# Gate weights loaded as rows and turned on TensorE, own terms moved to the first projection, most of tile 0's exponentials computed during projection, and neighbour and attention sums split

A Trainium2 kernel in raw Bass, reviewed for correctness before it was run.

## The reference

~~~python
import numpy as np
import jax
import jax.numpy as jnp
def _softmax(x, axis=-1):
    return jax.nn.softmax(x, axis=axis)
def _gelu(x):
    return jax.nn.gelu(x, approximate=True)
def _silu(x):
    return jax.nn.silu(x)
def _sigmoid(x):
    return jax.nn.sigmoid(x)
def _layernorm(x, axis=-1, eps=1e-05):
    m = jnp.mean(x, axis=axis, keepdims=True)
    v = jnp.var(x, axis=axis, keepdims=True)
    return (x - m) / jnp.sqrt(v + eps)
def _scatter_add(tgt, idx, src, axis=0):
    return tgt.at[idx].add(src)
def _segment_sum(src, seg, n):
    return jax.ops.segment_sum(src, seg, n)
kernel_name = 'mk_adj_resnorm_d1_adj_r2_a66e38'
def setup_inputs(seed: int=0):
    np.random.seed(seed)
    _w = jnp.asarray
    def _rec_inputs():
        import jax
        import jax.numpy as jnp
        _gk = jax.random.key(seed)
        x = -0.0005963 + 1.001 * jax.random.normal(jax.random.fold_in(_gk, 1), (2048, 256), jnp.float32)
        _w = (1.0 + jnp.arange(2048, dtype=jnp.float32)) ** (-0.5)
        _w = _w / _w.mean()
        _pij = jnp.clip(0.0078125 * _w[:, None] * _w[None, :], 0.0, 1.0)
        _a = jax.random.uniform(jax.random.fold_in(_gk, 2), (2048, 2048)) < _pij
        _af = _a.astype(jnp.float32)
        adj = _af
        return (x, adj)
    x, adj = _rec_inputs()
    def _L0_gnn_setup():
        import jax, jax.numpy as jnp
        import numpy as np
        N = 3072
        D_IN = 256
        D_OUT = 256
        DENSITY = 0.005
        key = jax.random.key(seed)
        ks = jax.random.split(key, 12)
        x = jax.random.normal(ks[0], (N, D_IN), dtype=jnp.float32)
        adj_a = (jax.random.uniform(ks[1], (N, N)) < DENSITY).astype(jnp.float32)
        adj_b = (jax.random.uniform(ks[2], (N, N)) < DENSITY).astype(jnp.float32)
        W_sa = jax.random.normal(ks[3], (D_IN, D_OUT), dtype=jnp.float32) * (1.414 / np.sqrt(D_IN + D_OUT))
        a_sa = jax.random.normal(ks[4], (1, 2 * D_OUT), dtype=jnp.float32) * (1.414 / np.sqrt(1 + 2 * D_OUT))
        stdv = 1.0 / np.sqrt(D_OUT)
        W_gcnb = jax.random.uniform(ks[5], (D_IN, D_OUT), minval=-stdv, maxval=stdv, dtype=jnp.float32)
        b_gcnb = jax.random.uniform(ks[6], (D_OUT,), minval=-stdv, maxval=stdv, dtype=jnp.float32)
        s = 1.0 / np.sqrt(2 * D_IN)
        Wa = jax.random.uniform(ks[7], (1, 2 * D_IN), minval=-s, maxval=s, dtype=jnp.float32)
        ba = jax.random.uniform(ks[8], (1,), minval=-s, maxval=s, dtype=jnp.float32)
        Wb = jax.random.uniform(ks[9], (1, 2 * D_IN), minval=-s, maxval=s, dtype=jnp.float32)
        bb = jax.random.uniform(ks[10], (1,), minval=-s, maxval=s, dtype=jnp.float32)
        return {'x': x, 'adj_a': adj_a, 'adj_b': adj_b, 'W_sa': W_sa, 'a_sa': a_sa, 'W_gcnb': W_gcnb, 'b_gcnb': b_gcnb, 'Wa': Wa, 'ba': ba, 'Wb': Wb, 'bb': bb}
    _L0_gnn_all = _L0_gnn_setup()
    _L0_gnn_in = {k: v for k, v in _L0_gnn_all.items() if k in ('W_sa', 'a_sa', 'W_gcnb', 'b_gcnb', 'Wa', 'ba', 'Wb', 'bb')}
    del _L0_gnn_all
    return {'x': x, 'adj': adj, 'L0_gnn_W_sa': _L0_gnn_in['W_sa'], 'L0_gnn_a_sa': _L0_gnn_in['a_sa'], 'L0_gnn_W_gcnb': _L0_gnn_in['W_gcnb'], 'L0_gnn_b_gcnb': _L0_gnn_in['b_gcnb'], 'L0_gnn_Wa': _L0_gnn_in['Wa'], 'L0_gnn_ba': _L0_gnn_in['ba'], 'L0_gnn_Wb': _L0_gnn_in['Wb'], 'L0_gnn_bb': _L0_gnn_in['bb']}
def reference(x, adj, L0_gnn_W_sa, L0_gnn_a_sa, L0_gnn_W_gcnb, L0_gnn_b_gcnb, L0_gnn_Wa, L0_gnn_ba, L0_gnn_Wb, L0_gnn_bb):
    import jax
    import jax.numpy as jnp
    def _L0_gnn_ref(x, adj_a, adj_b, W_sa, a_sa, W_gcnb, b_gcnb, Wa, ba, Wb, bb):
        import jax, jax.numpy as jnp
        import numpy as np
        N = 3072
        D_IN = 256
        D_OUT = 256
        DENSITY = 0.005
        type_sum_a = adj_a @ x
        type_sum_b = adj_b @ x
        attn_a = jax.nn.sigmoid(jnp.concatenate([type_sum_a, x], axis=1) @ Wa.T + ba)
        attn_b = jax.nn.sigmoid(jnp.concatenate([type_sum_b, x], axis=1) @ Wb.T + bb)
        h = x @ W_sa
        Hd = h.shape[1]
        s_left = h @ a_sa[0, :Hd]
        s_right = h @ a_sa[0, Hd:]
        scores = s_left[:, None] + s_right[None, :]
        e = jnp.where(adj_a != 0, jnp.exp(-jax.nn.leaky_relu(scores, 0.01)), 0.0)
        attn = e / (jnp.sum(e, axis=1, keepdims=True) + 1e-05)
        x_a = attn @ h
        x_b = adj_b @ (x @ W_gcnb) + b_gcnb
        return jax.nn.sigmoid(attn_a * x_a + attn_b * x_b)
    x = _layernorm(x + _L0_gnn_ref(x, adj, adj, L0_gnn_W_sa, L0_gnn_a_sa, L0_gnn_W_gcnb, L0_gnn_b_gcnb, L0_gnn_Wa, L0_gnn_ba, L0_gnn_Wb, L0_gnn_bb), axis=-1)
    return x
_drawn_inputs = setup_inputs
def setup_inputs(seed=0):
    import zlib
    import numpy as np
    out = dict(_drawn_inputs(seed))
    spreads = {}
    factors = {'L0_gnn_a_sa': 3.375, 'L0_gnn_b_gcnb': 8.0, 'L0_gnn_Wa': 3.152}
    for name, (base, spread) in spreads.items():
        noise = np.random.default_rng([zlib.crc32(name.encode()), seed]).standard_normal(out[name].shape)
        drawn = base * np.exp(spread * noise) if base else spread * noise
        out[name] = jnp.asarray(drawn.astype(out[name].dtype))
    for name, factor in factors.items():
        out[name] = (out[name] * factor).astype(out[name].dtype)
    return out
~~~

## The kernel before

This version passed the check below.

~~~python
import concourse.bass as bass
from concourse import mybir
from contextlib import ExitStack
def gated_two_relation_gnn_kernel(
    nc: bass.Bass,
    x: bass.AP,
    adj: bass.AP,
    W_sa: bass.AP,
    a_sa: bass.AP,
    W_g: bass.AP,
    b_g: bass.AP,
    Wa: bass.AP,
    ba: bass.AP,
    Wb: bass.AP,
    bb: bass.AP,
    out: bass.AP,
):
    fp32 = mybir.dt.float32
    f32r = mybir.dt.float32r
    u8 = mybir.dt.uint8
    ALU = mybir.AluOpType
    ACT = mybir.ActivationFunctionType
    AX = mybir.AxisListType
    P = 128
    N, D = x.shape
    NT = N // P
    NC = D // P
    PACK = 4
    NB = NT // PACK
    EW = D + 2
    MW = D + 2
    GW = D + 4
    SLOPE = 0.01
    EPS_DEN, EPS_LN = 1e-05, 1e-05
    x_v = x.rearrange("(b p q) d -> p b (q d)", b=NB, q=PACK)
    adj_v = adj.rearrange("(b p q) j -> b q p j", b=NB, q=PACK)
    out_v = out.rearrange("(b p q) d -> b q p d", b=NB, q=PACK)
    ctx = ExitStack()
    with ctx:
        def sb(name, shape, dt=fp32):
            return ctx.enter_context(nc.sbuf_tensor(name, shape, dt))
        def pb(name):
            return ctx.enter_context(nc.psum_tensor(name, [P, 512], fp32))
        def sem(name):
            return ctx.enter_context(nc.semaphore(name))
        xs = sb("xs", [P, NT, D])
        wsa = sb("wsa", [P, NC, EW])
        wg = sb("wg", [P, NC, GW])
        a_bc = sb("a_bc", [P, 2, D])
        bg_bc = sb("bg_bc", [P, D])
        gate_bias = sb("gate_bias", [P, 2])
        adj_in = sb("adj_in", [P, 2, N])
        ident = sb("ident", [P, P])
        ones = sb("ones", [P, P])
        eps = sb("eps", [P, 1])
        minus_half = sb("minus_half", [P, 1])
        x_slot = sb("x_slot", [P, 2, D])
        xT = sb("xT", [P, 2, NC, P])
        hD = sb("hD", [P, NT, EW])
        xw_hi = sb("xw_hi", [P, NT, MW], f32r)
        xw_lo = sb("xw_lo", [P, NT, MW], f32r)
        s_rl = sb("s_rl", [P, NT, 2])
        dc = sb("dc", [P, NT, 2])
        gate_own = sb("gate_own", [P, NT, 2])
        wprod = sb("wprod", [P, 2 * NC, D])
        sl_sq = sb("sl_sq", [P, 2, P])
        sl_bc = sb("sl_bc", [P, NT, P])
        mask8 = sb("mask8", [P, 2, N], u8)
        maskT = sb("maskT", [P, 2, NT, P], f32r)
        su = sb("su", [P, NT, P])
        sg = sb("sg", [P, NT, P])
        eT = sb("eT", [P, 2, NT, P])
        gz = sb("gz", [P, 2])
        gt = sb("gt", [P, 2])
        gate = sb("gate", [P, 2])
        den = sb("den", [P, 1])
        rden = sb("rden", [P, 1])
        coef = sb("coef", [P, 1])
        xb_bias = sb("xb_bias", [P, D])
        xb_gated = sb("xb_gated", [P, D])
        mix = sb("mix", [P, D])
        tmix = sb("tmix", [P, D])
        res = sb("res", [P, D])
        stats = sb("stats", [P, 6])
        mean_var = sb("mean_var", [P, 2])
        var_eps = sb("var_eps", [P, 1])
        rstd = sb("rstd", [P, 1])
        y = sb("y", [P, 2, D])
        pT = [pb("pT0"), pb("pT1")]
        pE = [pb("pE0"), pb("pE1")]
        pM = [pb("pM0"), pb("pM1")]
        pS = [pb("pS0"), pb("pS1")]
        x_in = [sem(f"x_in{b}") for b in range(NB)]
        w_in = sem("w_in")
        small_in = sem("small_in")
        adj_arrived = [sem("adj_arrived0"), sem("adj_arrived1")]
        zeros_set = sem("zeros_set")
        const = sem("const")
        wprod_done = sem("wprod_done")
        wcol_done = sem("wcol_done")
        x_slot_full = sem("x_slot_full")
        xT_made = sem("xT_made")
        xT_copied = sem("xT_copied")
        proj_done = sem("proj_done")
        dc_done = sem("dc_done")
        hi_done = sem("hi_done")
        sq_done = sem("sq_done")
        pE_read = sem("pE_read")
        pM_read = sem("pM_read")
        hD_col_done = sem("hD_col_done")
        slT_made = sem("slT_made")
        sl_bc_done = sem("sl_bc_done")
        encoded = sem("encoded")
        maskT_made = sem("maskT_made")
        decoded = sem("decoded")
        su_done = sem("su_done")
        sg_done = sem("sg_done")
        eT_done = sem("eT_done")
        sums_done = sem("sums_done")
        gz_done = sem("gz_done")
        gt_done = sem("gt_done")
        gate_done = sem("gate_done")
        den_done = sem("den_done")
        rden_done = sem("rden_done")
        coef_done = sem("coef_done")
        xb_bias_done = sem("xb_bias_done")
        xb_gated_done = sem("xb_gated_done")
        mix_done = sem("mix_done")
        tmix_done = sem("tmix_done")
        res_done = sem("res_done")
        stats_done = sem("stats_done")
        var_done = sem("var_done")
        var_eps_done = sem("var_eps_done")
        rstd_done = sem("rstd_done")
        y_done = sem("y_done")
        y_out = [sem("y_out0"), sem("y_out1")]
        block = ctx.enter_context(nc.Block())
        def steps(eng, first, last, body):
            pairs = (last - first) // 2
            if pairs > 1:
                with eng.Fori(0, pairs) as r:
                    for t in (first, first + 1):
                        body(r * 2 + t, t % 2, r + t // 2)
            else:
                for t in range(first, first + 2 * pairs):
                    body(t, t % 2, t // 2)
            if (last - first) % 2:
                body(last - 1, (last - 1) % 2, (last - 1) // 2)
        def from_tile(t, n):
            return not isinstance(t, int) or t >= n
        @block.sync
        def _(sp):
            for b in range(NB):
                sp.dma_start(xs[:, PACK * b:PACK * (b + 1), :].rearrange("p q d -> p (q d)"),
                             x_v[:, b, :]).then_inc(x_in[b], 16)
            def load(b, q):
                sp.dma_start(adj_in[:, q % 2, :], adj_v[b, q]).then_inc(adj_arrived[q % 2], 16)
            def store(b, q):
                sp.wait_ge(y_done, b * PACK + (q + 1))
                sp.dma_start(out_v[b, q], y[:, q % 2, :]).then_inc(y_out[q % 2], 16)
            load(0, 0)
            load(0, 1)
            for q in range(2, PACK):
                sp.wait_ge(encoded, q - 1)
                load(0, q)
            with sp.Fori(0, NB - 1) as b:
                for q in range(PACK):
                    sp.wait_ge(encoded, b * PACK + (q + PACK - 1))
                    load(b + 1, q)
                    store(b, q)
            for q in range(PACK):
                store(NB - 1, q)
            for slot in range(2):
                sp.wait_ge(y_out[slot], 16 * (NT // 2))
        @block.gpsimd
        def _(pool):
            nc.gpsimd.memset(ident[:], 0.0).then_inc(zeros_set, 1)
            pool.wait_ge(zeros_set, 1)
            nc.gpsimd.affine_select(out=ident[:], in_=ident[:], compare_op=ALU.not_equal, fill=1.0,
                                    base=0, pattern=[[-1, P]], channel_multiplier=1).then_inc(const, 1)
            nc.gpsimd.memset(ones[:], 1.0).then_inc(const, 1)
            nc.gpsimd.memset(eps[:], EPS_LN).then_inc(const, 1)
            nc.gpsimd.memset(minus_half[:], -0.5).then_inc(const, 1)
            nc.gpsimd.memset(hD[:, :, D + 1], 0.0).then_inc(const, 1)
            def fill_slot(k, slot, _):
                if from_tile(k, 2):
                    pool.wait_ge(xT_made, k - 1)
                nc.gpsimd.tensor_copy(x_slot[:, slot, :], xs[:, k, :]).then_inc(x_slot_full, 1)
            for b in range(NB):
                pool.wait_ge(x_in[b], 16)
                if b == 0:
                    fill_slot(0, 0, 0)
                    fill_slot(1, 1, 0)
                    steps(pool, 2, PACK, fill_slot)
                else:
                    steps(pool, PACK * b, PACK * (b + 1), fill_slot)
            def inverse_deviation(t, *_):
                pool.wait_ge(var_done, t + 1)
                nc.gpsimd.tensor_tensor(var_eps[:], mean_var[:, 1:2], eps[:], ALU.add).then_inc(var_eps_done, 1)
                pool.wait_ge(var_eps_done, t + 1)
                nc.gpsimd.tensor_tensor(rstd[:], var_eps[:], minus_half[:], ALU.pow).then_inc(rstd_done, 1)
            pool.wait_ge(const, 5)
            steps(pool, 0, NT, inverse_deviation)
        @block.scalar
        def _(act):
            act.dma_start(wsa[:, :, 0:D], W_sa.rearrange("(c p) n -> p c n", p=P)).then_inc(w_in, 16)
            act.dma_start(a_bc[:].rearrange("p s n -> p (s n)"), a_sa.to_broadcast([P, 2 * D])).then_inc(w_in, 16)
            act.dma_start(wg[:, :, 0:D], W_g.rearrange("(c p) n -> p c n", p=P)).then_inc(w_in, 16)
            with nc.allow_non_contiguous_dma(reason="columns of 128 weights"):
                for n, w in enumerate((Wa, Wb)):
                    for half in range(2):
                        col = D + 2 * half + n
                        act.dma_start(wg[:, :, col], w[0, half * D:(half + 1) * D].rearrange("(c p) -> p c", p=P)
                                      ).then_inc(w_in, 16)
            act.dma_start(bg_bc[:], b_g.rearrange("(o n) -> o n", o=1).to_broadcast([P, D])).then_inc(small_in, 16)
            act.dma_start(gate_bias[:, 0:1], ba.rearrange("(o n) -> o n", o=1).to_broadcast([P, 1])).then_inc(small_in, 16)
            act.dma_start(gate_bias[:, 1:2], bb.rearrange("(o n) -> o n", o=1).to_broadcast([P, 1])).then_inc(small_in, 16)
            def projected(k, slot, _):
                act.wait_ge(proj_done, k + 1)
                nc.scalar.activation(dc[:, k, :], pE[slot][:, D:D + 2], ACT.Exp, scale=-SLOPE).then_inc(dc_done, 1)
                nc.scalar.activation(xw_hi[:, k, :], pM[slot][:, 0:MW], ACT.Copy).then_inc(hi_done, 1)
            def keep_sl(k, slot, _):
                act.wait_ge(slT_made, k + 1)
                nc.scalar.activation(sl_bc[:, k, :], pS[slot][:, 0:P], ACT.Copy).then_inc(sl_bc_done, 1)
            def projected_and_keep(k, slot, half):
                projected(k, slot, half)
                keep_sl(k - 1, 1 - slot, half)
            projected(0, 0, 0)
            steps(act, 1, NT, projected_and_keep)
            keep_sl(NT - 1, 1, 0)
            def decode(t, slot):
                act.wait_ge(maskT_made, t + 1)
                if from_tile(t, 2):
                    act.wait_ge(sums_done, t - 1)
                nc.scalar.activation(
                    maskT[:, slot].rearrange("p (b q) i -> p b q i", q=PACK),
                    pT[slot][:, :].bitcast(u8).rearrange("p (b i q) -> p b q i", b=NB, q=PACK),
                    ACT.Copy, bias=-1.0).then_inc(decoded, 1)
            def exponentials(t):
                act.wait_ge(su_done, t + 1)
                if from_tile(t, 1):
                    act.wait_ge(eT_done, t)
                nc.scalar.activation(sg[:].rearrange("p k i -> p (k i)"), su[:].rearrange("p k i -> p (k i)"),
                                     ACT.Exp, scale=SLOPE - 1.0).then_inc(sg_done, 1)
            def gates(t):
                act.wait_ge(gz_done, t + 1)
                nc.scalar.activation(gt[:], gz[:], ACT.Tanh, scale=0.5).then_inc(gt_done, 1)
            def squash(t):
                act.wait_ge(mix_done, t + 1)
                nc.scalar.activation(tmix[:], mix[:], ACT.Tanh, scale=0.5).then_inc(tmix_done, 1)
            decode(0, 0)
            exponentials(0)
            decode(1, 1)
            exponentials(1)
            def beside_sums(t, slot, _):
                decode(t + 1, 1 - slot)
                gates(t - 1)
                exponentials(t + 1)
                squash(t - 1)
            steps(act, 1, NT - 1, beside_sums)
            for t in (NT - 2, NT - 1):
                gates(t)
                squash(t)
        @block.vector
        def _(dve):
            dve.wait_ge(w_in, 16 * 7)
            n = 0
            for c in range(NC):
                for side, col in ((1, D), (0, D + 1)):
                    nc.vector.tensor_tensor(wprod[:, n, :], wsa[:, c, 0:D], a_bc[:, side, :], ALU.mult).then_inc(wprod_done, 1)
                    n += 1
                    dve.wait_ge(wprod_done, n)
                    nc.vector.reduce_sum(wsa[:, c, col:col + 1], wprod[:, n - 1, :], axis=AX.X).then_inc(wcol_done, 1)
            def copy_xT(k, slot):
                dve.wait_ge(xT_made, k + 1)
                if from_tile(k, 2):
                    dve.wait_ge(proj_done, k - 1)
                nc.vector.tensor_copy(xT[:, slot].rearrange("p c i -> p (c i)"), pT[slot][:, 0:D]).then_inc(xT_copied, 1)
            def projected(k, slot):
                dve.wait_ge(dc_done, k + 1)
                if from_tile(k, 2):
                    dve.wait_ge(slT_made, k - 1)
                nc.vector.tensor_scalar(sl_sq[:, slot, :], ones[:], pE[slot][:, D + 1:D + 2], None,
                                        ALU.mult).then_inc(sq_done, 1)
                nc.vector.tensor_scalar(hD[:, k, 0:D], pE[slot][:, 0:D], dc[:, k, 0:1], None, ALU.mult)
                nc.vector.tensor_copy(s_rl[:, k, :], pE[slot][:, D:D + 2]).then_inc(pE_read, 1)
                dve.wait_ge(hi_done, k + 1)
                nc.vector.tensor_tensor(xw_lo[:, k, :], pM[slot][:, 0:MW], xw_hi[:, k, :].bitcast(fp32), ALU.subtract)
                nc.vector.tensor_tensor(gate_own[:, k, :], pM[slot][:, MW:GW], gate_bias[:], ALU.add).then_inc(pM_read, 1)
            def copy_and_projected(k, slot, _):
                copy_xT(k + 1, 1 - slot)
                projected(k, slot)
            def encode(t, slot, half):
                dve.wait_ge(adj_arrived[slot], half * 16 + 16)
                if from_tile(t, 2):
                    dve.wait_ge(maskT_made, t - 1)
                nc.vector.tensor_scalar(mask8[:, slot, :], adj_in[:, slot, :], 0.0, 1.0,
                                        ALU.not_equal, ALU.add).then_inc(encoded, 1)
            dve.wait_ge(const, 5)
            dve.wait_ge(small_in, 48)
            copy_xT(0, 0)
            copy_and_projected(0, 0, 0)
            copy_and_projected(1, 1, 0)
            steps(dve, 2, NT // 2, copy_and_projected)
            encode(0, 0, 0)
            steps(dve, NT // 2, NT - 1, copy_and_projected)
            encode(1, 1, 0)
            projected(NT - 1, 1)
            nc.vector.tensor_copy(hD[:, :, D], dc[:, :, 0]).then_inc(hD_col_done, 1)
            dve.wait_ge(pE_read, NT)
            dve.wait_ge(pM_read, NT)
            dve.wait_ge(sl_bc_done, NT)
            def add_s(t):
                if from_tile(t, 1):
                    dve.wait_ge(sg_done, t)
                nc.vector.tensor_tensor(su[:], sl_bc[:, t, :].unsqueeze(1).to_broadcast([P, NT, P]),
                                        s_rl[:, :, 0].unsqueeze(2).to_broadcast([P, NT, P]), ALU.add).then_inc(su_done, 1)
            def weigh(t, slot):
                dve.wait_ge(sg_done, t + 1)
                dve.wait_ge(decoded, t + 1)
                if from_tile(t, 2):
                    dve.wait_ge(sums_done, t - 1)
                flat = "p k i -> p (k i)"
                nc.vector.scalar_tensor_tensor(eT[:, slot].rearrange(flat), sg[:].rearrange(flat), 1.0,
                                               maskT[:, slot].bitcast(fp32).rearrange(flat),
                                               ALU.min, ALU.mult).then_inc(eT_done, 1)
            def gate_logits(t, slot):
                dve.wait_ge(sums_done, t + 1)
                nc.vector.tensor_tensor(gz[:], pM[slot][:, D:D + 2], gate_own[:, t, :], ALU.add).then_inc(gz_done, 1)
                nc.vector.tensor_scalar(den[:], pE[slot][:, D:D + 1], dc[:, t, 1:2], EPS_DEN,
                                        ALU.mult, ALU.add).then_inc(den_done, 1)
                dve.wait_ge(den_done, t + 1)
                nc.vector.reciprocal(rden[:], den[:]).then_inc(rden_done, 1)
            def mix_sums(t, slot):
                dve.wait_ge(gt_done, t + 1)
                nc.vector.tensor_scalar(gate[:], gt[:], 0.5, 0.5, ALU.mult, ALU.add).then_inc(gate_done, 1)
                dve.wait_ge(gate_done, t + 1)
                dve.wait_ge(rden_done, t + 1)
                nc.vector.tensor_scalar(coef[:], gate[:, 0:1], dc[:, t, 1:2], rden[:, 0:1],
                                        ALU.mult, ALU.mult).then_inc(coef_done, 1)
                nc.vector.tensor_scalar(xb_bias[:], bg_bc[:], gate[:, 1:2], None, ALU.mult).then_inc(xb_bias_done, 1)
                dve.wait_ge(xb_bias_done, t + 1)
                nc.vector.scalar_tensor_tensor(xb_gated[:], pM[slot][:, 0:D], gate[:, 1:2], xb_bias[:],
                                               ALU.mult, ALU.add).then_inc(xb_gated_done, 1)
                dve.wait_ge(coef_done, t + 1)
                dve.wait_ge(xb_gated_done, t + 1)
                nc.vector.scalar_tensor_tensor(mix[:], pE[slot][:, 0:D], coef[:, 0:1], xb_gated[:],
                                               ALU.mult, ALU.add).then_inc(mix_done, 1)
            def residual(t):
                dve.wait_ge(tmix_done, t + 1)
                nc.vector.scalar_tensor_tensor(res[:], tmix[:], 0.5, xs[:, t, :], ALU.mult, ALU.add).then_inc(res_done, 1)
                dve.wait_ge(res_done, t + 1)
                nc.vector.bn_stats(stats[:], res[:]).then_inc(stats_done, 1)
            def variance(t):
                nc.vector.bn_aggr(mean_var[:], stats[:]).then_inc(var_done, 1)
            def normalise(t, slot, half):
                dve.wait_ge(rstd_done, t + 1)
                if from_tile(t, 2):
                    dve.wait_ge(y_out[slot], half * 16)
                nc.vector.tensor_scalar(y[:, slot, :], res[:], mean_var[:, 0:1], rstd[:, 0:1],
                                        ALU.subtract, ALU.mult).then_inc(y_done, 1)
            add_s(0)
            weigh(0, 0)
            add_s(1)
            encode(2, 0, 1)
            weigh(1, 1)
            def beside_sums(t, slot, half):
                add_s(t + 1)
                if from_tile(t, 2):
                    normalise(t - 2, slot, half - 1)
                gate_logits(t - 1, 1 - slot)
                mix_sums(t - 1, 1 - slot)
                if not isinstance(t, int) or t + 2 < NT:
                    encode(t + 2, slot, half + 1)
                residual(t - 1)
                dve.wait_ge(stats_done, t)
                weigh(t + 1, 1 - slot)
                variance(t - 1)
            for t in (1, 2, 3):
                beside_sums(t, t % 2, t // 2)
            steps(dve, 4, NT - 2, beside_sums)
            beside_sums(NT - 2, 0, NT // 2 - 1)
            normalise(NT - 3, 1, NT // 2 - 2)
            for t in (NT - 2, NT - 1):
                gate_logits(t, t % 2)
                mix_sums(t, t % 2)
                residual(t)
                dve.wait_ge(stats_done, t + 1)
                variance(t)
                normalise(t, t % 2, t // 2)
        @block.tensor
        def _(pe):
            def transpose_x(k, slot):
                pe.wait_ge(x_slot_full, k + 1)
                if from_tile(k, 2):
                    pe.wait_ge(xT_copied, k - 1)
                for c in range(NC):
                    last = nc.tensor.transpose(pT[slot][:, c * P:(c + 1) * P], x_slot[:, slot, c * P:(c + 1) * P], ident[:])
                last.then_inc(xT_made, 1)
            def project(k, slot):
                pe.wait_ge(xT_copied, k + 1)
                if from_tile(k, 2):
                    pe.wait_ge(pE_read, k - 1)
                    pe.wait_ge(pM_read, k - 1)
                for c in range(NC):
                    nc.tensor.matmul(pE[slot][:, 0:EW], xT[:, slot, c, :], wsa[:, c, :], start=c == 0, stop=c == NC - 1)
                for c in range(NC):
                    last = nc.tensor.matmul(pM[slot][:, 0:GW], xT[:, slot, c, :], wg[:, c, :],
                                            start=c == 0, stop=c == NC - 1)
                last.then_inc(proj_done, 1)
            def transpose_sl(k, slot):
                pe.wait_ge(sq_done, k + 1)
                if from_tile(k, 2):
                    pe.wait_ge(sl_bc_done, k - 1)
                nc.tensor.transpose(pS[slot][:, 0:P], sl_sq[:, slot, :], ident[:]).then_inc(slT_made, 1)
            def all_three(k, slot, _):
                transpose_x(k + 1, 1 - slot)
                project(k, slot)
                transpose_sl(k - 1, 1 - slot)
            pe.wait_ge(const, 5)
            transpose_x(0, 0)
            transpose_x(1, 1)
            pe.wait_ge(w_in, 16 * 7)
            pe.wait_ge(wcol_done, 2 * NC)
            project(0, 0)
            all_three(1, 1, 0)
            all_three(2, 0, 1)
            steps(pe, 3, NT - 1, all_three)
            project(NT - 1, 1)
            transpose_sl(NT - 2, 0)
            transpose_sl(NT - 1, 1)
            def transpose_mask(t, slot):
                pe.wait_ge(encoded, t + 1)
                if from_tile(t, 2):
                    pe.wait_ge(decoded, t - 1)
                words = mask8[:, slot, :].bitcast(fp32)
                for b in range(NB):
                    last = nc.tensor.transpose(pT[slot][:, b * P:(b + 1) * P], words[:, b * P:(b + 1) * P], ident[:])
                last.then_inc(maskT_made, 1)
            def sums(t, slot):
                pe.wait_ge(decoded, t + 1)
                pe.wait_ge(eT_done, t + 1)
                if from_tile(t, 2):
                    pe.wait_ge(mix_done, t - 1)
                for k in range(NT):
                    ends = dict(start=k == 0, stop=k == NT - 1)
                    nc.tensor.matmul(pE[slot][:, 0:EW], eT[:, slot, k, :], hD[:, k, :], **ends)
                    nc.tensor.matmul(pM[slot][:, 0:MW], maskT[:, slot, k, :], xw_hi[:, k, :], start=k == 0, stop=False)
                    last = nc.tensor.matmul(pM[slot][:, 0:MW], maskT[:, slot, k, :], xw_lo[:, k, :],
                                            start=False, stop=k == NT - 1)
                last.then_inc(sums_done, 1)
            pe.wait_ge(xT_copied, NT)
            transpose_mask(0, 0)
            transpose_mask(1, 1)
            pe.wait_ge(hD_col_done, 1)
            pe.wait_ge(hi_done, NT)
            pe.wait_ge(pM_read, NT)
            sums(0, 0)
            def transposes_and_sums(t, slot, _):
                transpose_mask(t + 1, 1 - slot)
                sums(t, slot)
            steps(pe, 1, NT - 1, transposes_and_sums)
            sums(NT - 1, 1)
_INS = ['x', 'adj', 'L0_gnn_W_sa', 'L0_gnn_a_sa', 'L0_gnn_W_gcnb', 'L0_gnn_b_gcnb', 'L0_gnn_Wa', 'L0_gnn_ba',
        'L0_gnn_Wb', 'L0_gnn_bb']
_OUT_SHAPE, _OUT_DTYPE = (2048, 256), 'float32'
def kernel(**inputs):
    import numpy as _np
    import concourse.bacc as _bacc
    from concourse import mybir as _mybir
    from concourse.bass_utils import run_bass_kernel_spmd as _run
    nc = _bacc.Bacc("TRN2", target_bir_lowering=False, num_devices=1)
    arrays, args = {}, []
    for name in _INS:
        a = _np.ascontiguousarray(inputs[name])
        arrays[f"in_{name}_dram"] = a
        args.append(nc.dram_tensor(f"in_{name}_dram", a.shape, _mybir.dt.from_np(a.dtype), kind="ExternalInput").ap())
    args.append(nc.dram_tensor("out_dram", _OUT_SHAPE, _mybir.dt.from_np(_np.dtype(_OUT_DTYPE)),
                               kind="ExternalOutput").ap())
    gated_two_relation_gnn_kernel(nc, *args)
    r = _run(nc, [arrays], core_ids=[0])
    return r.results[0]["out_dram"]
~~~

## The change

The change replaces the scattered column loads of the gate weights by two row loads and a small matmul with the identity, and puts the gates' own-node terms beside the scores in `wsa`. Most of tile 0's exponentials are computed while the projections still run, using a per-partition exponent bias `sr_neg`. The aggregation is split into `neighbour_sums` and `attention_sums`, so gate work can begin before the attention sum ends. One `pS` bank is given up for `pU`, which holds the turned gate columns and later the even mask transposes.

~~~diff
--- before.py
+++ after.py
@@ -26,11 +26,11 @@
     NT = N // P
     NC = D // P
     PACK = 4
     NB = NT // PACK
-    EW = D + 2
+    EW = D + 1
     MW = D + 2
-    GW = D + 4
+    HW = D + 4
     SLOPE = 0.01
     EPS_DEN, EPS_LN = 1e-05, 1e-05
     x_v = x.rearrange("(b p q) d -> p b (q d)", b=NB, q=PACK)
     adj_v = adj.rearrange("(b p q) j -> b q p j", b=NB, q=PACK)
@@ -43,10 +43,11 @@
             return ctx.enter_context(nc.psum_tensor(name, [P, 512], fp32))
         def sem(name):
             return ctx.enter_context(nc.semaphore(name))
         xs = sb("xs", [P, NT, D])
-        wsa = sb("wsa", [P, NC, EW])
-        wg = sb("wg", [P, NC, GW])
+        wsa = sb("wsa", [P, NC, HW])
+        wg = sb("wg", [P, NC, MW])
+        gate_rows = sb("gate_rows", [4, D])
         a_bc = sb("a_bc", [P, 2, D])
         bg_bc = sb("bg_bc", [P, D])
         gate_bias = sb("gate_bias", [P, 2])
         adj_in = sb("adj_in", [P, 2, N])
@@ -55,14 +56,14 @@
         eps = sb("eps", [P, 1])
         minus_half = sb("minus_half", [P, 1])
         x_slot = sb("x_slot", [P, 2, D])
         xT = sb("xT", [P, 2, NC, P])
-        hD = sb("hD", [P, NT, EW])
+        hD = sb("hD", [P, NT, EW + 1])
         xw_hi = sb("xw_hi", [P, NT, MW], f32r)
         xw_lo = sb("xw_lo", [P, NT, MW], f32r)
-        s_rl = sb("s_rl", [P, NT, 2])
-        dc = sb("dc", [P, NT, 2])
+        s_own = sb("s_own", [P, NT, 4])
         gate_own = sb("gate_own", [P, NT, 2])
+        sr_neg = sb("sr_neg", [P, NT, 1])
         wprod = sb("wprod", [P, 2 * NC, D])
         sl_sq = sb("sl_sq", [P, 2, P])
         sl_bc = sb("sl_bc", [P, NT, P])
         mask8 = sb("mask8", [P, 2, N], u8)
@@ -88,10 +89,13 @@
         y = sb("y", [P, 2, D])
         pT = [pb("pT0"), pb("pT1")]
         pE = [pb("pE0"), pb("pE1")]
         pM = [pb("pM0"), pb("pM1")]
-        pS = [pb("pS0"), pb("pS1")]
+        pS = pb("pS")
+        pU = pb("pU")
+        pMask = [pU, pT[1]]
         x_in = [sem(f"x_in{b}") for b in range(NB)]
+        rows_in = sem("rows_in")
         w_in = sem("w_in")
         small_in = sem("small_in")
         adj_arrived = [sem("adj_arrived0"), sem("adj_arrived1")]
         zeros_set = sem("zeros_set")
@@ -101,23 +105,29 @@
         x_slot_full = sem("x_slot_full")
         xT_made = sem("xT_made")
         xT_copied = sem("xT_copied")
         proj_done = sem("proj_done")
+        gate_cols_made = sem("gate_cols_made")
+        gate_cols_copied = sem("gate_cols_copied")
         dc_done = sem("dc_done")
+        sr_neg_done = sem("sr_neg_done")
+        gate_own_done = sem("gate_own_done")
         hi_done = sem("hi_done")
         sq_done = sem("sq_done")
         pE_read = sem("pE_read")
         pM_read = sem("pM_read")
-        hD_col_done = sem("hD_col_done")
         slT_made = sem("slT_made")
         sl_bc_done = sem("sl_bc_done")
         encoded = sem("encoded")
         maskT_made = sem("maskT_made")
         decoded = sem("decoded")
         su_done = sem("su_done")
         sg_done = sem("sg_done")
+        sg0_done = sem("sg0_done")
+        eT0_done = sem("eT0_done")
         eT_done = sem("eT_done")
-        sums_done = sem("sums_done")
+        nbr_done = sem("nbr_done")
+        att_done = sem("att_done")
         gz_done = sem("gz_done")
         gt_done = sem("gt_done")
         gate_done = sem("gate_done")
         den_done = sem("den_done")
@@ -180,9 +190,8 @@
                                     base=0, pattern=[[-1, P]], channel_multiplier=1).then_inc(const, 1)
             nc.gpsimd.memset(ones[:], 1.0).then_inc(const, 1)
             nc.gpsimd.memset(eps[:], EPS_LN).then_inc(const, 1)
             nc.gpsimd.memset(minus_half[:], -0.5).then_inc(const, 1)
-            nc.gpsimd.memset(hD[:, :, D + 1], 0.0).then_inc(const, 1)
             def fill_slot(k, slot, _):
                 if from_tile(k, 2):
                     pool.wait_ge(xT_made, k - 1)
                 nc.gpsimd.tensor_copy(x_slot[:, slot, :], xs[:, k, :]).then_inc(x_slot_full, 1)
@@ -198,60 +207,72 @@
                 pool.wait_ge(var_done, t + 1)
                 nc.gpsimd.tensor_tensor(var_eps[:], mean_var[:, 1:2], eps[:], ALU.add).then_inc(var_eps_done, 1)
                 pool.wait_ge(var_eps_done, t + 1)
                 nc.gpsimd.tensor_tensor(rstd[:], var_eps[:], minus_half[:], ALU.pow).then_inc(rstd_done, 1)
-            pool.wait_ge(const, 5)
+            pool.wait_ge(const, 4)
             steps(pool, 0, NT, inverse_deviation)
         @block.scalar
         def _(act):
+            for n, w in enumerate((Wa, Wb)):
+                act.dma_start(gate_rows[n:n + 3:2, :], w.rearrange("o (s n) -> (o s) n", s=2)).then_inc(rows_in, 16)
             act.dma_start(wsa[:, :, 0:D], W_sa.rearrange("(c p) n -> p c n", p=P)).then_inc(w_in, 16)
             act.dma_start(a_bc[:].rearrange("p s n -> p (s n)"), a_sa.to_broadcast([P, 2 * D])).then_inc(w_in, 16)
             act.dma_start(wg[:, :, 0:D], W_g.rearrange("(c p) n -> p c n", p=P)).then_inc(w_in, 16)
-            with nc.allow_non_contiguous_dma(reason="columns of 128 weights"):
-                for n, w in enumerate((Wa, Wb)):
-                    for half in range(2):
-                        col = D + 2 * half + n
-                        act.dma_start(wg[:, :, col], w[0, half * D:(half + 1) * D].rearrange("(c p) -> p c", p=P)
-                                      ).then_inc(w_in, 16)
             act.dma_start(bg_bc[:], b_g.rearrange("(o n) -> o n", o=1).to_broadcast([P, D])).then_inc(small_in, 16)
             act.dma_start(gate_bias[:, 0:1], ba.rearrange("(o n) -> o n", o=1).to_broadcast([P, 1])).then_inc(small_in, 16)
             act.dma_start(gate_bias[:, 1:2], bb.rearrange("(o n) -> o n", o=1).to_broadcast([P, 1])).then_inc(small_in, 16)
-            def projected(k, slot, _):
+            act.wait_ge(gate_cols_made, 1)
+            cols = pU[:, 0:4 * NC].rearrange("p (c n) -> p c n", c=NC)
+            nc.scalar.activation(wg[:, :, D:D + 2], cols[:, :, 0:2], ACT.Copy).then_inc(gate_cols_copied, 1)
+            nc.scalar.activation(wsa[:, :, D + 2:D + 4], cols[:, :, 2:4], ACT.Copy).then_inc(gate_cols_copied, 1)
+            def projected(k, slot):
                 act.wait_ge(proj_done, k + 1)
-                nc.scalar.activation(dc[:, k, :], pE[slot][:, D:D + 2], ACT.Exp, scale=-SLOPE).then_inc(dc_done, 1)
+                nc.scalar.activation(hD[:, k, D:D + 2], pE[slot][:, D:D + 2], ACT.Exp, scale=-SLOPE).then_inc(dc_done, 1)
                 nc.scalar.activation(xw_hi[:, k, :], pM[slot][:, 0:MW], ACT.Copy).then_inc(hi_done, 1)
-            def keep_sl(k, slot, _):
+            def keep_sl(k):
                 act.wait_ge(slT_made, k + 1)
-                nc.scalar.activation(sl_bc[:, k, :], pS[slot][:, 0:P], ACT.Copy).then_inc(sl_bc_done, 1)
-            def projected_and_keep(k, slot, half):
-                projected(k, slot, half)
-                keep_sl(k - 1, 1 - slot, half)
-            projected(0, 0, 0)
-            steps(act, 1, NT, projected_and_keep)
-            keep_sl(NT - 1, 1, 0)
+                nc.scalar.activation(sl_bc[:, k, :], pS[:, 0:P], ACT.Copy).then_inc(sl_bc_done, 1)
+            def exponentials_0(k):
+                act.wait_ge(sr_neg_done, k + 1)
+                nc.scalar.activation(sg[:, k, :], sl_bc[:, 0, :], ACT.Exp, bias=sr_neg[:, k, :],
+                                     scale=SLOPE - 1.0).then_inc(sg0_done, 1)
+            def projected_and_last(k, slot, _):
+                projected(k, slot)
+                keep_sl(k - 1)
+                exponentials_0(k - 1)
             def decode(t, slot):
                 act.wait_ge(maskT_made, t + 1)
                 if from_tile(t, 2):
-                    act.wait_ge(sums_done, t - 1)
+                    act.wait_ge(att_done, t - 1)
                 nc.scalar.activation(
                     maskT[:, slot].rearrange("p (b q) i -> p b q i", q=PACK),
-                    pT[slot][:, :].bitcast(u8).rearrange("p (b i q) -> p b q i", b=NB, q=PACK),
+                    pMask[slot][:, :].bitcast(u8).rearrange("p (b i q) -> p b q i", b=NB, q=PACK),
                     ACT.Copy, bias=-1.0).then_inc(decoded, 1)
             def exponentials(t):
-                act.wait_ge(su_done, t + 1)
-                if from_tile(t, 1):
-                    act.wait_ge(eT_done, t)
+                act.wait_ge(su_done, t)
+                if from_tile(t, 2):
+                    act.wait_ge(eT_done, t - 1)
+                else:
+                    act.wait_ge(eT0_done, NB)
                 nc.scalar.activation(sg[:].rearrange("p k i -> p (k i)"), su[:].rearrange("p k i -> p (k i)"),
                                      ACT.Exp, scale=SLOPE - 1.0).then_inc(sg_done, 1)
             def gates(t):
                 act.wait_ge(gz_done, t + 1)
                 nc.scalar.activation(gt[:], gz[:], ACT.Tanh, scale=0.5).then_inc(gt_done, 1)
             def squash(t):
                 act.wait_ge(mix_done, t + 1)
                 nc.scalar.activation(tmix[:], mix[:], ACT.Tanh, scale=0.5).then_inc(tmix_done, 1)
+            projected(0, 0)
+            projected(1, 1)
+            keep_sl(0)
+            act.wait_ge(sl_bc_done, 1)
+            exponentials_0(0)
+            steps(act, 2, NT // 2, projected_and_last)
             decode(0, 0)
-            exponentials(0)
+            steps(act, NT // 2, NT, projected_and_last)
+            exponentials_0(NT - 1)
             decode(1, 1)
+            keep_sl(NT - 1)
             exponentials(1)
             def beside_sums(t, slot, _):
                 decode(t + 1, 1 - slot)
                 gates(t - 1)
@@ -262,9 +283,9 @@
                 gates(t)
                 squash(t)
         @block.vector
         def _(dve):
-            dve.wait_ge(w_in, 16 * 7)
+            dve.wait_ge(w_in, 32)
             n = 0
             for c in range(NC):
                 for side, col in ((1, D), (0, D + 1)):
                     nc.vector.tensor_tensor(wprod[:, n, :], wsa[:, c, 0:D], a_bc[:, side, :], ALU.mult).then_inc(wprod_done, 1)
@@ -281,13 +302,15 @@
                 if from_tile(k, 2):
                     dve.wait_ge(slT_made, k - 1)
                 nc.vector.tensor_scalar(sl_sq[:, slot, :], ones[:], pE[slot][:, D + 1:D + 2], None,
                                         ALU.mult).then_inc(sq_done, 1)
-                nc.vector.tensor_scalar(hD[:, k, 0:D], pE[slot][:, 0:D], dc[:, k, 0:1], None, ALU.mult)
-                nc.vector.tensor_copy(s_rl[:, k, :], pE[slot][:, D:D + 2]).then_inc(pE_read, 1)
+                nc.vector.tensor_scalar(sr_neg[:, k, :], pE[slot][:, D:D + 1], SLOPE - 1.0, None,
+                                        ALU.mult).then_inc(sr_neg_done, 1)
+                nc.vector.tensor_scalar(hD[:, k, 0:D], pE[slot][:, 0:D], hD[:, k, D:D + 1], None, ALU.mult)
+                nc.vector.tensor_copy(s_own[:, k, :], pE[slot][:, D:HW]).then_inc(pE_read, 1)
                 dve.wait_ge(hi_done, k + 1)
-                nc.vector.tensor_tensor(xw_lo[:, k, :], pM[slot][:, 0:MW], xw_hi[:, k, :].bitcast(fp32), ALU.subtract)
-                nc.vector.tensor_tensor(gate_own[:, k, :], pM[slot][:, MW:GW], gate_bias[:], ALU.add).then_inc(pM_read, 1)
+                nc.vector.tensor_tensor(xw_lo[:, k, :], pM[slot][:, 0:MW], xw_hi[:, k, :].bitcast(fp32),
+                                        ALU.subtract).then_inc(pM_read, 1)
             def copy_and_projected(k, slot, _):
                 copy_xT(k + 1, 1 - slot)
                 projected(k, slot)
             def encode(t, slot, half):
@@ -295,56 +318,65 @@
                 if from_tile(t, 2):
                     dve.wait_ge(maskT_made, t - 1)
                 nc.vector.tensor_scalar(mask8[:, slot, :], adj_in[:, slot, :], 0.0, 1.0,
                                         ALU.not_equal, ALU.add).then_inc(encoded, 1)
-            dve.wait_ge(const, 5)
+            dve.wait_ge(const, 4)
             dve.wait_ge(small_in, 48)
             copy_xT(0, 0)
             copy_and_projected(0, 0, 0)
             copy_and_projected(1, 1, 0)
-            steps(dve, 2, NT // 2, copy_and_projected)
+            steps(dve, 2, NT // 2 - 2, copy_and_projected)
             encode(0, 0, 0)
-            steps(dve, NT // 2, NT - 1, copy_and_projected)
+            steps(dve, NT // 2 - 2, NT - 1, copy_and_projected)
             encode(1, 1, 0)
             projected(NT - 1, 1)
-            nc.vector.tensor_copy(hD[:, :, D], dc[:, :, 0]).then_inc(hD_col_done, 1)
+            dve.wait_ge(decoded, 1)
+            for b in range(NB):
+                dve.wait_ge(sg0_done, PACK * (b + 1))
+                part = slice(PACK * b, PACK * (b + 1))
+                last = nc.vector.scalar_tensor_tensor(
+                    eT[:, 0, part].rearrange("p k i -> p (k i)"), sg[:, part].rearrange("p k i -> p (k i)"), 1.0,
+                    maskT[:, 0, part].bitcast(fp32).rearrange("p k i -> p (k i)"), ALU.min, ALU.mult)
+                last.then_inc(eT0_done, 1)
             dve.wait_ge(pE_read, NT)
-            dve.wait_ge(pM_read, NT)
-            dve.wait_ge(sl_bc_done, NT)
+            nc.vector.tensor_tensor(gate_own[:], s_own[:, :, 2:4],
+                                    gate_bias[:].unsqueeze(1).to_broadcast([P, NT, 2]), ALU.add).then_inc(gate_own_done, 1)
             def add_s(t):
-                if from_tile(t, 1):
-                    dve.wait_ge(sg_done, t)
+                dve.wait_ge(sl_bc_done, t + 1)
+                if from_tile(t, 2):
+                    dve.wait_ge(sg_done, t - 1)
                 nc.vector.tensor_tensor(su[:], sl_bc[:, t, :].unsqueeze(1).to_broadcast([P, NT, P]),
-                                        s_rl[:, :, 0].unsqueeze(2).to_broadcast([P, NT, P]), ALU.add).then_inc(su_done, 1)
+                                        s_own[:, :, 0].unsqueeze(2).to_broadcast([P, NT, P]), ALU.add).then_inc(su_done, 1)
             def weigh(t, slot):
-                dve.wait_ge(sg_done, t + 1)
+                dve.wait_ge(sg_done, t)
                 dve.wait_ge(decoded, t + 1)
                 if from_tile(t, 2):
-                    dve.wait_ge(sums_done, t - 1)
+                    dve.wait_ge(att_done, t - 1)
                 flat = "p k i -> p (k i)"
                 nc.vector.scalar_tensor_tensor(eT[:, slot].rearrange(flat), sg[:].rearrange(flat), 1.0,
                                                maskT[:, slot].bitcast(fp32).rearrange(flat),
                                                ALU.min, ALU.mult).then_inc(eT_done, 1)
             def gate_logits(t, slot):
-                dve.wait_ge(sums_done, t + 1)
+                dve.wait_ge(nbr_done, t + 1)
                 nc.vector.tensor_tensor(gz[:], pM[slot][:, D:D + 2], gate_own[:, t, :], ALU.add).then_inc(gz_done, 1)
-                nc.vector.tensor_scalar(den[:], pE[slot][:, D:D + 1], dc[:, t, 1:2], EPS_DEN,
-                                        ALU.mult, ALU.add).then_inc(den_done, 1)
-                dve.wait_ge(den_done, t + 1)
-                nc.vector.reciprocal(rden[:], den[:]).then_inc(rden_done, 1)
-            def mix_sums(t, slot):
+            def gated_neighbours(t, slot):
                 dve.wait_ge(gt_done, t + 1)
                 nc.vector.tensor_scalar(gate[:], gt[:], 0.5, 0.5, ALU.mult, ALU.add).then_inc(gate_done, 1)
                 dve.wait_ge(gate_done, t + 1)
-                dve.wait_ge(rden_done, t + 1)
-                nc.vector.tensor_scalar(coef[:], gate[:, 0:1], dc[:, t, 1:2], rden[:, 0:1],
-                                        ALU.mult, ALU.mult).then_inc(coef_done, 1)
                 nc.vector.tensor_scalar(xb_bias[:], bg_bc[:], gate[:, 1:2], None, ALU.mult).then_inc(xb_bias_done, 1)
                 dve.wait_ge(xb_bias_done, t + 1)
                 nc.vector.scalar_tensor_tensor(xb_gated[:], pM[slot][:, 0:D], gate[:, 1:2], xb_bias[:],
                                                ALU.mult, ALU.add).then_inc(xb_gated_done, 1)
+            def mix_sums(t, slot):
+                dve.wait_ge(att_done, t + 1)
+                nc.vector.tensor_scalar(den[:], pE[slot][:, D:D + 1], hD[:, t, D + 1:D + 2], EPS_DEN,
+                                        ALU.mult, ALU.add).then_inc(den_done, 1)
+                dve.wait_ge(den_done, t + 1)
+                nc.vector.reciprocal(rden[:], den[:]).then_inc(rden_done, 1)
+                dve.wait_ge(rden_done, t + 1)
+                nc.vector.tensor_scalar(coef[:], gate[:, 0:1], hD[:, t, D + 1:D + 2], rden[:, 0:1],
+                                        ALU.mult, ALU.mult).then_inc(coef_done, 1)
                 dve.wait_ge(coef_done, t + 1)
-                dve.wait_ge(xb_gated_done, t + 1)
                 nc.vector.scalar_tensor_tensor(mix[:], pE[slot][:, 0:D], coef[:, 0:1], xb_gated[:],
                                                ALU.mult, ALU.add).then_inc(mix_done, 1)
             def residual(t):
                 dve.wait_ge(tmix_done, t + 1)
@@ -358,18 +390,18 @@
                 if from_tile(t, 2):
                     dve.wait_ge(y_out[slot], half * 16)
                 nc.vector.tensor_scalar(y[:, slot, :], res[:], mean_var[:, 0:1], rstd[:, 0:1],
                                         ALU.subtract, ALU.mult).then_inc(y_done, 1)
-            add_s(0)
-            weigh(0, 0)
             add_s(1)
             encode(2, 0, 1)
+            dve.wait_ge(gate_own_done, 1)
             weigh(1, 1)
             def beside_sums(t, slot, half):
                 add_s(t + 1)
+                gate_logits(t - 1, 1 - slot)
                 if from_tile(t, 2):
                     normalise(t - 2, slot, half - 1)
-                gate_logits(t - 1, 1 - slot)
+                gated_neighbours(t - 1, 1 - slot)
                 mix_sums(t - 1, 1 - slot)
                 if not isinstance(t, int) or t + 2 < NT:
                     encode(t + 2, slot, half + 1)
                 residual(t - 1)
@@ -382,8 +414,9 @@
             beside_sums(NT - 2, 0, NT // 2 - 1)
             normalise(NT - 3, 1, NT // 2 - 2)
             for t in (NT - 2, NT - 1):
                 gate_logits(t, t % 2)
+                gated_neighbours(t, t % 2)
                 mix_sums(t, t % 2)
                 residual(t)
                 dve.wait_ge(stats_done, t + 1)
                 variance(t)
@@ -402,66 +435,86 @@
                 if from_tile(k, 2):
                     pe.wait_ge(pE_read, k - 1)
                     pe.wait_ge(pM_read, k - 1)
                 for c in range(NC):
-                    nc.tensor.matmul(pE[slot][:, 0:EW], xT[:, slot, c, :], wsa[:, c, :], start=c == 0, stop=c == NC - 1)
+                    nc.tensor.matmul(pE[slot][:, 0:HW], xT[:, slot, c, :], wsa[:, c, :], start=c == 0, stop=c == NC - 1)
                 for c in range(NC):
-                    last = nc.tensor.matmul(pM[slot][:, 0:GW], xT[:, slot, c, :], wg[:, c, :],
+                    last = nc.tensor.matmul(pM[slot][:, 0:MW], xT[:, slot, c, :], wg[:, c, :],
                                             start=c == 0, stop=c == NC - 1)
                 last.then_inc(proj_done, 1)
             def transpose_sl(k, slot):
                 pe.wait_ge(sq_done, k + 1)
-                if from_tile(k, 2):
-                    pe.wait_ge(sl_bc_done, k - 1)
-                nc.tensor.transpose(pS[slot][:, 0:P], sl_sq[:, slot, :], ident[:]).then_inc(slT_made, 1)
+                if from_tile(k, 1):
+                    pe.wait_ge(sl_bc_done, k)
+                nc.tensor.transpose(pS[:, 0:P], sl_sq[:, slot, :], ident[:]).then_inc(slT_made, 1)
             def all_three(k, slot, _):
                 transpose_x(k + 1, 1 - slot)
                 project(k, slot)
                 transpose_sl(k - 1, 1 - slot)
-            pe.wait_ge(const, 5)
-            transpose_x(0, 0)
-            transpose_x(1, 1)
-            pe.wait_ge(w_in, 16 * 7)
-            pe.wait_ge(wcol_done, 2 * NC)
-            project(0, 0)
-            all_three(1, 1, 0)
-            all_three(2, 0, 1)
-            steps(pe, 3, NT - 1, all_three)
-            project(NT - 1, 1)
-            transpose_sl(NT - 2, 0)
-            transpose_sl(NT - 1, 1)
             def transpose_mask(t, slot):
                 pe.wait_ge(encoded, t + 1)
                 if from_tile(t, 2):
                     pe.wait_ge(decoded, t - 1)
                 words = mask8[:, slot, :].bitcast(fp32)
                 for b in range(NB):
-                    last = nc.tensor.transpose(pT[slot][:, b * P:(b + 1) * P], words[:, b * P:(b + 1) * P], ident[:])
+                    last = nc.tensor.transpose(pMask[slot][:, b * P:(b + 1) * P], words[:, b * P:(b + 1) * P], ident[:])
                 last.then_inc(maskT_made, 1)
-            def sums(t, slot):
+            def neighbour_sums(t, slot):
                 pe.wait_ge(decoded, t + 1)
-                pe.wait_ge(eT_done, t + 1)
-                if from_tile(t, 2):
-                    pe.wait_ge(mix_done, t - 1)
+                if from_tile(t, 2):
+                    pe.wait_ge(xb_gated_done, t - 1)
                 for k in range(NT):
-                    ends = dict(start=k == 0, stop=k == NT - 1)
-                    nc.tensor.matmul(pE[slot][:, 0:EW], eT[:, slot, k, :], hD[:, k, :], **ends)
+                    if isinstance(t, int) and t == 0 and k == NT - 1:
+                        pe.wait_ge(hi_done, NT)
+                        pe.wait_ge(pM_read, NT)
                     nc.tensor.matmul(pM[slot][:, 0:MW], maskT[:, slot, k, :], xw_hi[:, k, :], start=k == 0, stop=False)
                     last = nc.tensor.matmul(pM[slot][:, 0:MW], maskT[:, slot, k, :], xw_lo[:, k, :],
                                             start=False, stop=k == NT - 1)
-                last.then_inc(sums_done, 1)
+                last.then_inc(nbr_done, 1)
+            def attention_sums(t, slot):
+                if from_tile(t, 1):
+                    pe.wait_ge(eT_done, t)
+                if from_tile(t, 2):
+                    pe.wait_ge(mix_done, t - 1)
+                for k in range(NT):
+                    if isinstance(t, int) and t == 0 and k % PACK == 0:
+                        pe.wait_ge(eT0_done, k // PACK + 1)
+                    last = nc.tensor.matmul(pE[slot][:, 0:EW], eT[:, slot, k, :], hD[:, k, 0:EW],
+                                            start=k == 0, stop=k == NT - 1)
+                last.then_inc(att_done, 1)
+            def beside_copies(t, slot, _):
+                transpose_mask(t + 1, 1 - slot)
+                neighbour_sums(t, slot)
+                attention_sums(t, slot)
+            pe.wait_ge(const, 4)
+            pe.wait_ge(rows_in, 32)
+            for c in range(NC):
+                last = nc.tensor.matmul(pU[:, 4 * c:4 * c + 4], gate_rows[0:4, c * P:(c + 1) * P], ident[0:4, 0:4],
+                                        start=True, stop=True)
+            last.then_inc(gate_cols_made, 1)
+            transpose_x(0, 0)
+            transpose_x(1, 1)
+            pe.wait_ge(w_in, 48)
+            pe.wait_ge(wcol_done, 2 * NC)
+            pe.wait_ge(gate_cols_copied, 2)
+            project(0, 0)
+            all_three(1, 1, 0)
+            steps(pe, 2, NT // 2, all_three)
+            transpose_mask(0, 0)
+            steps(pe, NT // 2, NT - 1, all_three)
+            project(NT - 1, 1)
             pe.wait_ge(xT_copied, NT)
-            transpose_mask(0, 0)
             transpose_mask(1, 1)
-            pe.wait_ge(hD_col_done, 1)
-            pe.wait_ge(hi_done, NT)
-            pe.wait_ge(pM_read, NT)
-            sums(0, 0)
-            def transposes_and_sums(t, slot, _):
-                transpose_mask(t + 1, 1 - slot)
-                sums(t, slot)
-            steps(pe, 1, NT - 1, transposes_and_sums)
-            sums(NT - 1, 1)
+            transpose_sl(NT - 2, 0)
+            pe.wait_ge(pE_read, NT - 1)
+            pe.wait_ge(pM_read, NT - 1)
+            neighbour_sums(0, 0)
+            transpose_sl(NT - 1, 1)
+            attention_sums(0, 0)
+            beside_copies(1, 1, 0)
+            steps(pe, 2, NT - 1, beside_copies)
+            neighbour_sums(NT - 1, 1)
+            attention_sums(NT - 1, 1)
 _INS = ['x', 'adj', 'L0_gnn_W_sa', 'L0_gnn_a_sa', 'L0_gnn_W_gcnb', 'L0_gnn_b_gcnb', 'L0_gnn_Wa', 'L0_gnn_ba',
         'L0_gnn_Wb', 'L0_gnn_bb']
 _OUT_SHAPE, _OUT_DTYPE = (2048, 256), 'float32'
 def kernel(**inputs):
~~~

## The check

The check is the build for the chip, then a run in the instruction-level simulator with its race detector on. The run must end, and the outputs must be finite and agree with the reference within bounds. The ways it can end:

A. it passes
B. a data race: two accesses to the same memory (SBUF, PSUM or DRAM) that nothing orders, a PSUM bank conflict among them
C. a semaphore race: a wait that different increments can meet, or an increment or clear that is not ordered with a wait and can change what the wait sees
D. deadlock or hang: instructions wait on each other for ever, whether the build finds the cycle, the simulator stops, or the run times out
E. NaN or inf turns up in an output or on the way
F. wrong values: finite, but they differ from the reference by more than the check allows
G. a read of memory that was never written or still holds another tile's data, or an access out of bounds
H. the build refuses the kernel: no space, an operand or instruction that the hardware rules do not allow, or a check of the builder such as low-precision accumulation
I. the chip stops the program with an error

## The review, before the run

**Weight loads and `w_in` (least trusted).** ACT issues three DMAs back to back, into `wsa`, `a_bc` and `wg`, each with `.then_inc(w_in, 16)`. The total is 48.
- PE waits for all of it: `pe.wait_ge(w_in, 48)`.
- DVE now has `dve.wait_ge(w_in, 32)`, then multiplies `wsa[:, c, 0:D]` by `a_bc`. It means "the first two have landed".
- Nothing holds the `wg` load back until that wait has passed, so its increments count too. 16 from `wsa` plus 16 from `wg` gives 32 with `a_bc` still in flight. With per-engine increments, 12 + 10 + 10 also gives 32.
- The Trainium skill's "DMA: Bandwidth & Descriptors" page says completion is not FIFO per issuing engine. It also says that DMAs in flight on one semaphore can fill each other's count. Issue order on the ACT queue therefore does not close this.
- The old wait was `16 * 7`, the full total. The other DMA waits are safe: `x_in[b]` is one semaphore per load, `rows_in` 32 and `small_in` 48 are full totals, and `adj_arrived` and `y_out` are per slot with the next transfer gated by the consumer.

**Gate columns.** `gate_rows[n:n+3:2, :]` fills rows 0,2 and 1,3, giving Wa-sum, Wb-sum, Wa-own, Wb-own. The K=4 matmul puts these in `pU[:, 4c:4c+4]`. Columns 0:2 go to `wg`, 2:4 to `wsa`. PE waits `gate_cols_copied` 2 before projecting and before reusing `pU`. Safe.

**PSUM.** pT, pE and pM take two banks each, pS and pU one each: eight.
- `pS`: `transpose_sl(k)` waits `sl_bc_done >= k`. Safe.
- `pMask`: `pT[1]` is reused after `xT_copied >= 16`; later reuse waits `decoded >= t-1`. Safe.
- `pM[0]` and `pE[0]` for tile 0 wait `pE_read` and `pM_read` 15, which is projection 14. The k=15 step waits `hi_done` and `pM_read` 16, which also frees `pE[1]` and `pM[1]`, since DVE reads pE before pM.
- Later tiles wait `xb_gated_done >= t-1` and `mix_done >= t-1`, the last readers of those slots.

**Shifted counts.** `add_s`, `exponentials` and `weigh` now start at tile 1, so `su_done`, `sg_done` and `eT_done` equal t after tile t. The waits t, t-1 and t match. Tile 0 uses `sg0_done` 4, 8, 12, 16 and `eT0_done` 1 to 4. `exponentials(1)` overwrites `sg` only after `eT0_done` 4.

**maskT and eT.** Both slots are rewritten after `att_done >= t-1`. Attention follows the neighbour sum in PE order, so both PE readers have finished.

**Dropped wait on `xb_gated_done` in `mix_sums`.** The `coef_done` wait is on a later DVE instruction, so it covers the earlier write. The old kernel already relied on that ordering for `xw_lo` under `pM_read`.

**Deadlock.** `encode(0)` follows DVE projection 5. PE needs it after step 7, and ACT decodes after its own step 7. `keep_sl(14)` needs `transpose_sl(14)`, which follows `transpose_mask(1)` and needs `encoded` 2. DVE provides that before projection 15. The steady loop only consumes results of the previous trip or earlier stages of the same trip. `const` is 4 everywhere, matching the removed memset.

**Trip counts.** PE runs 2..7, 8..14, then 15. DVE runs 2..5, 6..14, then 15. ACT runs 2..7 and 8..15. Slot parities hold.

**Layout and numerics.** `hD` is 258 wide but only `0:EW` (257) enters the sum, so the left-score column stays out. `exp(-.99*sl + sr_neg)` equals the old exponent. SBUF use is roughly 170 KiB per partition. Nothing unwritten is read once the loads have landed.

Chances: A 12%, B 6%, C 74%, D 2%, E 1%, F 1%, G 1%, H 2%, I 1%.

Forecast: C

## The result

The version failed with a semaphore race.

~~~text
SemaphoreRace: DVE (I-519) waits for semaphore $105 w_in >= 32, which can be met by Activation (I-282) (incremented it to 16), Activation (I-283) (incremented it to 32) and also by Activation (I-283) (incremented it to 32), Activation (I-284) (incremented it to 48): on hardware the wait may pass after either.
~~~

## The repair

A later version passed the same check. Against the failing version:

~~~diff
--- before.py
+++ after.py
@@ -95,7 +95,8 @@
         pMask = [pU, pT[1]]
         x_in = [sem(f"x_in{b}") for b in range(NB)]
         rows_in = sem("rows_in")
-        w_in = sem("w_in")
+        wsa_in = sem("wsa_in")
+        wg_in = sem("wg_in")
         small_in = sem("small_in")
         adj_arrived = [sem("adj_arrived0"), sem("adj_arrived1")]
         zeros_set = sem("zeros_set")
@@ -214,9 +215,9 @@
         def _(act):
             for n, w in enumerate((Wa, Wb)):
                 act.dma_start(gate_rows[n:n + 3:2, :], w.rearrange("o (s n) -> (o s) n", s=2)).then_inc(rows_in, 16)
-            act.dma_start(wsa[:, :, 0:D], W_sa.rearrange("(c p) n -> p c n", p=P)).then_inc(w_in, 16)
-            act.dma_start(a_bc[:].rearrange("p s n -> p (s n)"), a_sa.to_broadcast([P, 2 * D])).then_inc(w_in, 16)
-            act.dma_start(wg[:, :, 0:D], W_g.rearrange("(c p) n -> p c n", p=P)).then_inc(w_in, 16)
+            act.dma_start(wsa[:, :, 0:D], W_sa.rearrange("(c p) n -> p c n", p=P)).then_inc(wsa_in, 16)
+            act.dma_start(a_bc[:].rearrange("p s n -> p (s n)"), a_sa.to_broadcast([P, 2 * D])).then_inc(wsa_in, 16)
+            act.dma_start(wg[:, :, 0:D], W_g.rearrange("(c p) n -> p c n", p=P)).then_inc(wg_in, 16)
             act.dma_start(bg_bc[:], b_g.rearrange("(o n) -> o n", o=1).to_broadcast([P, D])).then_inc(small_in, 16)
             act.dma_start(gate_bias[:, 0:1], ba.rearrange("(o n) -> o n", o=1).to_broadcast([P, 1])).then_inc(small_in, 16)
             act.dma_start(gate_bias[:, 1:2], bb.rearrange("(o n) -> o n", o=1).to_broadcast([P, 1])).then_inc(small_in, 16)
@@ -284,7 +285,7 @@
                 squash(t)
         @block.vector
         def _(dve):
-            dve.wait_ge(w_in, 32)
+            dve.wait_ge(wsa_in, 32)
             n = 0
             for c in range(NC):
                 for side, col in ((1, D), (0, D + 1)):
@@ -493,7 +494,7 @@
             last.then_inc(gate_cols_made, 1)
             transpose_x(0, 0)
             transpose_x(1, 1)
-            pe.wait_ge(w_in, 48)
+            pe.wait_ge(wg_in, 16)
             pe.wait_ge(wcol_done, 2 * NC)
             pe.wait_ge(gate_cols_copied, 2)
             project(0, 0)
~~~

## Why

**The fault.** ACT issues three DMAs in a row, and all three count on one semaphore:
- `act.dma_start(wsa[:, :, 0:D], ...).then_inc(w_in, 16)`
- `act.dma_start(a_bc[:]..., ...).then_inc(w_in, 16)`
- `act.dma_start(wg[:, :, 0:D], ...).then_inc(w_in, 16)`

The total is 48. DVE was changed to `dve.wait_ge(w_in, 32)`, which fits the first two loads only if they also complete first. No line holds the `wg` load back until DVE's wait has passed, so its 16 can be part of the 32.

**How the message arises.** `w_in` counts 16, 32 and 48 in issue order, so I-282, I-283 and I-284 are the loads of `wsa`, `a_bc` and `wg`. The tool names two sets that meet the wait on I-519. One is I-282 with I-283, the intended pair. The other is I-283 with I-284, that is `a_bc` and `wg` with `wsa` still in flight.

By the same arithmetic `wsa` and `wg` give 32 without `a_bc`. The message does not print that pair.

What follows the wait is the multiply of `wsa[:, c, 0:D]` by `a_bc[:, side, :]`. Its sums become the score columns `D` and `D + 1` of `wsa`, so an early pass could corrupt every attention score.

The earlier kernel put seven DMAs on `w_in` and waited on both engines for `16 * 7`. A wait for the full total can be met in only one way. The change cut the DMAs to three, and lowered PE's wait to the new total, 48, but DVE's to a part of it.

**The repair.** `wsa_in` now counts the `wsa` and `a_bc` loads, and `wg_in` counts the `wg` load. `dve.wait_ge(wsa_in, 32)` is the full total of its semaphore, so both operands have landed whatever order the DMAs finish in. This is a cure: the `wg` load can no longer contribute to the count.

PE's wait became `pe.wait_ge(wg_in, 16)`, again a full total. PE also reads `wsa`, but needs no wait of its own on `wsa_in`. The next line, `pe.wait_ge(wcol_done, 2 * NC)`, passes only after DVE's reductions, and those come after DVE's wait on `wsa_in`. PE's old wait for 48 was sound; its line changed only because `w_in` was split.

Every line of the repair belongs to this one fault. The rest of the change stands unaltered in the version that passed, including the single `pS` bank, `pU`, tile 0's early weights and the split sums.

**Not settled.** The printed output is the race alone. It does not show whether the simulated values were wrong. Raising DVE's wait to 48 on the old semaphore should also remove the ambiguity, at the price of waiting for `wg` (not run).

## On a chip

Yes, it could do harm: DVE could multiply stale bytes of `wsa` or `a_bc` and get wrong score columns with no error. This rests on the Trainium skill's "DMA: Bandwidth & Descriptors" page, which says that completion is not FIFO per issuing engine and reports stale reads on trn2 when two DMAs in flight shared a semaphore. How often it would strike in this kernel is not shown.

## The review in hindsight

The review chose C and named the right wait. The step that decided it was to compare the new `dve.wait_ge(w_in, 32)` with the total of 48, and then ask whether anything stops the third DMA's increments from coming first: "Nothing holds the `wg` load back until that wait has passed, so its increments count too." It also set the old `16 * 7` beside it as a full total, which explains why this wait did not race in the earlier version.

Its first worked example was `wsa` with `wg`, leaving `a_bc` in flight. The tool printed the pair `a_bc` with `wg`, leaving `wsa` in flight. Both follow from the same arithmetic, so this is not a flaw. The version that passed differs only in this semaphore, which agrees with the places the review marked safe, as far as the check reaches.

## What to carry to other kernels

When several DMAs in flight count on one semaphore, a wait for less than their full total does not say which of them have landed, even when one engine issued them in order. When a change lowers a wait so that a consumer can start sooner, add up every increment that can reach the semaphore before the wait passes, and compare. Give the group that a consumer needs its own semaphore and wait for its full total. An engine that drops a direct wait must still be ordered through another, as PE is here through `wcol_done`.
